# A change to a kernel

A Trainium2 kernel in Tile for eight cores. Each change is traced through the code before it is run; then its result is given, and at the end why.

## The inputs

From the reference program:

~~~python
kernel_name = 'mk_seq_preln_d1_jaxref_r8_56d71a'
_drawn_inputs = setup_float32
def setup_float32(seed: int=0):
    np.random.seed(seed)
    _w = jnp.asarray
    def _L0_attn_setup():
        import math
        import jax, jax.numpy as jnp
        import numpy as np
        B, T, H = (2, 256, 128)
        NH, WINDOW = (16, 32)
        HD = H // NH
        key = jax.random.key(0)
        ks = jax.random.split(key, 4)
        x = jax.random.normal(ks[0], (B, T, H), dtype=jnp.float32)
        W_qkv = jax.random.normal(ks[1], (H, 3 * H), dtype=jnp.float32) * (1.0 / math.sqrt(H))
        b_qkv = jnp.zeros((3 * H,), dtype=jnp.float32)
        W_out = jax.random.normal(ks[2], (H, H), dtype=jnp.float32) * (1.0 / math.sqrt(H))
        b_out = jnp.zeros((H,), dtype=jnp.float32)
        return {'x': x, 'W_qkv': W_qkv, 'b_qkv': b_qkv, 'W_out': W_out, 'b_out': b_out}
    _L0_attn_in = _L0_attn_setup()
    def _L0_ffn_setup():
        import jax, jax.numpy as jnp
        import numpy as np
        DIM = 128
        HID = 512
        E = 8
        TOPK = 2
        ALPHA = 2.0
        B, T = (1, 256)
        DOWN_SCALE = 0.01
        key = jax.random.key(0)
        ks = jax.random.split(key, 8)
        s = 1.0 / np.sqrt(DIM)
        sh = 1.0 / np.sqrt(HID)
        return {'x': jax.random.normal(ks[0], (B, T, DIM), jnp.float32), 'w_router': jax.random.uniform(ks[1], (DIM, E), jnp.float32, -s, s), 'w_up': jax.random.uniform(ks[2], (E - 1, DIM, HID), jnp.float32, -s, s), 'w_gate': jax.random.uniform(ks[3], (E - 1, DIM, HID), jnp.float32, -s, s), 'w_down': jax.random.normal(ks[4], (E - 1, HID, DIM), jnp.float32) * DOWN_SCALE, 'ws_up': jax.random.uniform(ks[5], (DIM, HID), jnp.float32, -s, s), 'ws_gate': jax.random.uniform(ks[6], (DIM, HID), jnp.float32, -s, s), 'ws_down': jax.random.normal(ks[7], (HID, DIM), jnp.float32) * DOWN_SCALE}
    _L0_ffn_in = _L0_ffn_setup()
    _d = {'L0_attn_x': _L0_attn_in['x'], 'L0_attn_W_qkv': _L0_attn_in['W_qkv'], 'L0_attn_b_qkv': _L0_attn_in['b_qkv'], 'L0_attn_W_out': _L0_attn_in['W_out'], 'L0_attn_b_out': _L0_attn_in['b_out'], 'L0_ffn_w_router': _L0_ffn_in['w_router'], 'L0_ffn_w_up': _L0_ffn_in['w_up'], 'L0_ffn_w_gate': _L0_ffn_in['w_gate'], 'L0_ffn_w_down': _L0_ffn_in['w_down'], 'L0_ffn_ws_up': _L0_ffn_in['ws_up'], 'L0_ffn_ws_gate': _L0_ffn_in['ws_gate'], 'L0_ffn_ws_down': _L0_ffn_in['ws_down']}
    _x0 = _d['L0_attn_x']
    _d['L0_attn_x'] = jax.random.normal(jax.random.fold_in(jax.random.key(0), 1), (8, 512, 128), dtype=_x0.dtype)
    del _x0
    return _d
def setup_float32(seed=0):
    import zlib
    import numpy as np
    out = dict(_drawn_inputs(seed))
    spreads = {'L0_attn_b_qkv': (0.0, 0.1), 'L0_attn_b_out': (0.0, 0.1)}
    factors = {'L0_ffn_w_router': 3.015,
     'L0_ffn_w_up': 2.869,
     'L0_ffn_w_gate': 2.977,
     'L0_ffn_w_down': 2.875}
    for name, (base, spread) in spreads.items():
        noise = np.random.default_rng([zlib.crc32(name.encode()), seed]).standard_normal(out[name].shape)
        drawn = base * np.exp(spread * noise) if base else spread * noise
        out[name] = jnp.asarray(drawn.astype(out[name].dtype))
    for name, factor in factors.items():
        out[name] = (out[name] * factor).astype(out[name].dtype)
    return out
def setup_inputs():
    return {k: jnp.asarray(v).astype(jnp.bfloat16) for k, v in setup_float32(0).items()}
~~~

## The kernel

This version passes the check below.

~~~python
import numpy as np
import ml_dtypes
import concourse.bass as bass
import concourse.tile as tile
from concourse import mybir
F32 = mybir.dt.float32
F16 = mybir.dt.float16
BF16 = mybir.dt.bfloat16
I32 = mybir.dt.int32
ACT = mybir.ActivationFunctionType
OP = mybir.AluOpType
AX = mybir.AxisListType
NEG = -1e30
def input_shard_spec():
    return {"L0_attn_x": (("core_a", "core_b", "hbm"), None, None)}
def _consts():
    p = np.arange(128)
    c = p // 32
    qq = p % 32
    k = np.arange(64)
    ident = np.eye(128)
    mask = np.where((k[None] >= qq[:, None] + 1) & (k[None] <= qq[:, None] + 32), 0.0, NEG)
    mask0 = np.where((k[None] >= 32) & (mask == 0.0), 0.0, NEG)
    irep = (qq[:, None] == np.arange(32)[None]).astype(np.float64)
    hm = ((qq[:, None] // 8) == np.arange(4)[None]).astype(np.float64)
    aneg = np.where((p % 8 == 0)[:, None], -1.0, 0.0) * np.ones((1, 64))
    tri = (p[:, None] >= p[None, :]).astype(np.float64)
    ones = np.ones((128, 128))
    iota = np.ones((128, 1)) * np.arange(256)[None]
    c16a = np.concatenate([ident, hm, aneg], axis=1).astype(np.float16)
    c16 = np.concatenate([tri, ones, iota], axis=1).astype(np.float16)
    cbf = np.concatenate([ident, mask, mask0, irep], axis=1).astype(ml_dtypes.bfloat16)
    return c16a, c16, cbf
def kernel(tc: tile.TileContext, ins: dict, outs: list) -> None:
    nc = tc.nc
    x = ins["L0_attn_x"]
    out = outs[0]
    c16a_np, c16_np, cbf_np = _consts()
    c16a_d = nc.inline_tensor(c16a_np, name="c16a")
    c16_d = nc.inline_tensor(c16_np, name="c16")
    cbf_d = nc.inline_tensor(cbf_np, name="cbf")
    from contextlib import ExitStack
    with ExitStack() as es:
        sb = es.enter_context(tc.tile_pool(name="sb", bufs=1))
        wk = es.enter_context(tc.tile_pool(name="wk", bufs=2))
        ps = es.enter_context(tc.tile_pool(name="ps", bufs=1, space=bass.MemoryType.PSUM))
        es_pro = ExitStack()
        ps_pro = es_pro.enter_context(tc.tile_pool(name="ps_pro", bufs=1, space=bass.MemoryType.PSUM))
        es_ms = ExitStack()
        es_ms.enter_context(tc.manual_schedule())
        ones32 = sb.tile([128, 16], F32, name="ones32")
        nc.vector.memset(ones32[:], 1.0)
        dummy = sb.tile([1, 2], F32, name="dummy")
        nc.scalar.activation(out=dummy[:, 0:1], in_=ones32[0:1, 0:1], func=ACT.Exp)
        xn_t = sb.tile([128, 2, 2, 128], BF16, name="x_nat")
        xr = x[0, :, :].rearrange("(h p j) d -> p h j d", h=2, p=128)
        nc.sync.dma_start(out=xn_t[:, 0, :, :], in_=xr[:, 0, :, :])
        c16a = sb.tile([128, c16a_np.shape[1]], F16, name="c16as")
        nc.scalar.dma_start(out=c16a[:], in_=c16a_d[:, :])
        nc.sync.dma_start(out=xn_t[:, 1, :, :], in_=xr[:, 1, :, :])
        wqkv = sb.tile([128, 384], BF16, name="wqkv")
        nc.sync.dma_start(out=wqkv[:], in_=ins["L0_attn_W_qkv"][:, :])
        cbf = sb.tile([128, cbf_np.shape[1]], BF16, name="cbfs")
        nc.scalar.dma_start(out=cbf[:], in_=cbf_d[:, :])
        bq3 = sb.tile([3, 128], BF16, name="bq3")
        nc.scalar.dma_start(out=bq3[:], in_=ins["L0_attn_b_qkv"][:].rearrange("(c p) -> c p", p=128))
        wout = sb.tile([128, 128], BF16, name="wout")
        nc.sync.dma_start(out=wout[:], in_=ins["L0_attn_W_out"][:, :])
        bo = sb.tile([128, 128], BF16, name="bo")
        nc.sync.dma_start(out=bo[:], in_=ins["L0_attn_b_out"][:].unsqueeze(0).to_broadcast([128, 128]))
        wr = sb.tile([128, 8], BF16, name="wr")
        nc.sync.dma_start(out=wr[:], in_=ins["L0_ffn_w_router"][:, :])
        c16 = sb.tile([128, c16_np.shape[1]], F16, name="c16s")
        nc.sync.dma_start(out=c16[:], in_=c16_d[:, :])
        wu = sb.tile([128, 8, 512], BF16, name="wu")
        wg = sb.tile([128, 8, 512], BF16, name="wg")
        wd = sb.tile([128, 8, 4, 128], BF16, name="wd")
        nc.sync.dma_start(out=wu[:, 7, :], in_=ins["L0_ffn_ws_up"][:, :])
        nc.sync.dma_start(out=wg[:, 7, :], in_=ins["L0_ffn_ws_gate"][:, :])
        for e in range(7):
            nc.sync.dma_start(out=wu[:, e, :], in_=ins["L0_ffn_w_up"][e, :, :])
            nc.sync.dma_start(out=wg[:, e, :], in_=ins["L0_ffn_w_gate"][e, :, :])
        nc.sync.dma_start(out=wd[:, 7, :, :], in_=ins["L0_ffn_ws_down"][:, :].rearrange("(j p) d -> p j d", p=128))
        for e in range(7):
            nc.sync.dma_start(out=wd[:, e, :, :], in_=ins["L0_ffn_w_down"][e, :, :].rearrange("(j p) d -> p j d", p=128))
        id16 = c16a[:, 0:128]
        hm = c16a[:, 128:132]
        aneg = c16a[:, 132:196]
        idbf = cbf[:, 0:128]
        mask = cbf[:, 128:192]
        mask0 = cbf[:, 192:256]
        irep = cbf[:, 256:288]
        tri16 = c16[:, 0:128]
        ones16 = c16[:, 128:256]
        iota16 = c16[:, 256:512]
        SC = 1.0 / np.sqrt(8.0)
        PE = nc.tensor
        mhalf = sb.tile([128, 2], F32, name="mhalf")
        nc.gpsimd.memset(mhalf[:], -0.5)
        zero = sb.tile([128, 256], BF16, name="zero")
        nc.vector.memset(zero[:], 0.0)
        xnT = sb.tile([128, 544], F16, name="xnT")
        nc.vector.memset(xnT[:, 0:32], 0.0)
        qT = sb.tile([128, 512], F16, name="qT")
        kT = sb.tile([128, 544], F16, name="kT")
        nc.vector.memset(kT[:, 0:32], 0.0)
        Qz = sb.tile([128, 4, 512], F16, name="Qz")
        Kz = sb.tile([128, 4, 544], F16, name="Kz")
        nc.vector.memset(Kz[:, :, 0:32], 0.0)
        VW = sb.tile([128, 8, 2, 16, 9], F16, name="VW")
        nc.gpsimd.memset(VW[:], 0.0)
        m16s = []
        for n in range(4):
            mt_ = sb.tile([128, 288], F16, name=f"m16_{n}")
            nc.vector.memset(mt_[:], 0.0)
            m16s.append(mt_)
        x1 = sb.tile([128, 4, 128], F32, name="x1")
        rgs, xn2s, xn2Ts, xss = [], [], [], []
        for hf in range(2):
            xn2s.append(sb.tile([128, 2, 128], F16, name=f"xn2_{hf}"))
            xn2Ts.append(sb.tile([128, 256], F16, name=f"xn2T_{hf}"))
            xss.append(sb.tile([128, 512], BF16, name=f"xs_{hf}"))
            rg = sb.tile([1, 18], I32, name=f"rg_{hf}")
            nc.vector.memset(rg[:, 15:16], -1)
            nc.vector.memset(rg[:, 16:17], 1)
            nc.vector.memset(rg[:, 17:18], 2)
            rgs.append(rg)
        mines = [sb.tile([128, 2, 128], BF16, name=f"mine{k}") for k in range(2)]
        everys = [sb.tile([128, 8, 256], BF16, name=f"every{k}") for k in range(2)]
        hmx = sb.tile([128, 4, 256], F16, name="hmx")
        bcol = sb.tile([128, 3], F32, name="bcol")
        bqs = sb.tile([128, 1], F32, name="bqs")
        xb = sb.tile([128, 4, 128], F32, name="xb")
        iota8 = sb.tile([128, 8], F32, name="iota8")
        T = {}
        def ln_stats(src, hf, nm):
            st = wk.tile([128, 2, 6], F32, name="st" + nm, tag="st" + nm)
            mv = T["mv" + nm, hf] = wk.tile([128, 2, 2], F32, name="mv" + nm, tag="mv" + nm)
            for k in range(2):
                nc.vector.bn_stats(out=st[:, k, :], in_=src[:, k, :])
            for k in range(2):
                nc.vector.bn_aggr(out=mv[:, k, :], in_=st[:, k, :])
            ve = wk.tile([128, 2], F32, name="ve" + nm, tag="ve" + nm)
            nc.vector.tensor_scalar(out=ve[:], in0=mv[:, :, 1], scalar1=1e-5, scalar2=None, op0=OP.add)
            rs = T["rs" + nm, hf] = wk.tile([128, 2], F32, name="rs" + nm, tag="rs" + nm)
            nc.gpsimd.tensor_tensor(out=rs[:], in0=ve[:], in1=mhalf[:], op=OP.pow)
        def ln_norm(src, dst, hf, nm):
            mv, rs = T["mv" + nm, hf], T["rs" + nm, hf]
            for k in range(2):
                nc.vector.tensor_scalar(out=dst[:, k, :], in0=src[:, k, :], scalar1=mv[:, k, 0:1],
                                        scalar2=rs[:, k:k + 1], op0=OP.subtract, op1=OP.mult)
        def warm(ap, n):
            for _ in range(n):
                nc.tensor.matmul(ap, lhsT=zero[:, 0:128], rhs=zero[:], start=True, stop=True)
        def p_bias():
            bps = ps.tile([128, 4], BF16, name="bps", tag="psA")
            nc.tensor.transpose(out=bps[:, 0:3], in_=bq3[:], identity=idbf[0:3, 0:3])
            nc.vector.tensor_copy(out=bcol[:], in_=bps[:, 0:3])
            nc.vector.tensor_scalar(out=bqs[:], in0=bcol[:, 0:1], scalar1=SC, scalar2=None, op0=OP.mult)
        def p_hmx():
            for g in range(4):
                nc.scalar.activation(out=hmx[:, g, :], in_=zero[:], func=ACT.Identity, bias=hm[:, g:g + 1])
        def p_norm(hf):
            xn = T["xn", hf] = wk.tile([128, 2, 128], F16, name="xn", tag="xn")
            ln_norm(xn_t[:, hf, :, :], xn, hf, "a")
        def p_T(hf):
            tp = ps.tile([128, 2, 128], F16, name="tp", tag="psA")
            for j in range(2):
                nc.tensor.transpose(out=tp[:, j, :], in_=T["xn", hf][:, j, :], identity=id16)
            nc.scalar.activation(out=xnT[:, 32 + 256 * hf:288 + 256 * hf].rearrange("d (p j) -> d j p", j=2), in_=tp[:],
                                 func=ACT.Copy)
        def p_qk(hf):
            ks = slice(32 + 256 * hf, 288 + 256 * hf)
            pk = T["pk", hf] = ps_pro.tile([128, 256], F32, name="pk", tag=f"pk{hf}")
            pq = T["pq", hf] = ps_pro.tile([128, 256], F32, name="pq", tag=f"pq{hf}")
            nc.tensor.matmul(pk[:], lhsT=wqkv[:, 128:256], rhs=xnT[:, ks], start=True, stop=True)
            nc.tensor.matmul(pq[:], lhsT=wqkv[:, 0:128], rhs=xnT[:, ks], start=True, stop=True)
        def p_q(hf):
            nc.scalar.activation(out=qT[:, 256 * hf:256 * hf + 256], in_=T["pq", hf][:], func=ACT.Identity,
                                 bias=bqs[:], scale=SC)
        def p_k(hf):
            ks = slice(32 + 256 * hf, 288 + 256 * hf)
            nc.vector.tensor_scalar(out=kT[:, ks], in0=T["pk", hf][:], scalar1=bcol[:, 1:2], scalar2=None, op0=OP.add)
        def p_kz(hf, part=None):
            lo, n = (0, 256) if part is None else (128 * part, 128)
            ks = slice(32 + 256 * hf + lo, 32 + 256 * hf + lo + n)
            nc.vector.tensor_tensor(out=Kz[:, :, ks], in0=kT[:, ks].unsqueeze(1).to_broadcast([128, 4, n]),
                                    in1=hmx[:, :, 0:n], op=OP.mult)
        def p_qz(hf):
            cs = slice(256 * hf, 256 * hf + 256)
            nc.gpsimd.tensor_tensor(out=Qz[:, :, cs], in0=qT[:, cs].unsqueeze(1).to_broadcast([128, 4, 256]), in1=hmx[:],
                                    op=OP.mult)
        def p_v(hf):
            pv = ps.tile([128, 4, 16, 8], F32, name="pv", tag="psA")
            for p4 in range(4):
                base = xnT[:, 64 * (4 * hf + p4):64 * (4 * hf + p4) + 96]
                for par in range(2):
                    nc.tensor.matmul(pv[64 * par:64 * par + 64, p4, :, :].rearrange("p a b -> p (a b)"),
                                     lhsT=base[:, 32 * par:32 * par + 64], rhs=wqkv[:, 256:384], start=True, stop=True)
            T["pv", hf] = pv
        def p_vwd(hf):
            pv = T["pv", hf]
            nc.vector.tensor_copy(out=VW[0:64, 4 * hf:4 * hf + 4, 0, :, 0:8], in_=pv[0:64])
        def p_vwa(hf):
            pv = T["pv", hf]
            nc.scalar.activation(out=VW[64:128, 4 * hf:4 * hf + 4, 1, :, 0:8], in_=pv[64:128], func=ACT.Copy)
        Ss, Ts, Mzs, PTs, Os = {}, {}, {}, {}, {}
        def scores(i, rp):
            u = Ss[i, rp] = ps_att.tile([128, 2, 512], F32, name="U", tag="U")
            for c in range(4):
                b = 4 * i + c
                mk = mask0 if b == 0 else mask
                for rl in range(2):
                    rr = slice(64 * rp + 32 * rl, 64 * rp + 32 * rl + 32)
                    o = u[32 * c:32 * c + 32, rl, 0:256].rearrange("p (g k) -> p g k", g=4)
                    nc.tensor.matmul(o, lhsT=qT[rr, 32 * b:32 * b + 32], rhs=Kz[rr, :, 32 * b:32 * b + 64],
                                     start=True, stop=False, tile_position=(rr.start, 32 * c))
                    nc.tensor.matmul(o, lhsT=irep[rr, :], rhs=mk[rr, :].unsqueeze(1).to_broadcast([32, 4, 64]),
                                     start=False, stop=True, tile_position=(rr.start, 32 * c))
        def rowmax(i, rp):
            m = m16s[2 * (i % 2) + rp]
            nc.vector.tensor_reduce(out=m[:, 0:288].rearrange("p (g x) -> p g x", x=72)[:, :, 0:64].rearrange(
                "p g (r y) -> p r g y", y=32)[:, :, :, 0], in_=Ss[i, rp][:, :, 0:256].rearrange("p r (g k) -> p r g k", g=4),
                axis=AX.X, op=OP.max)
        def maxT(i, rp):
            u = Ss[i, rp]
            hp = slice(64 * rp, 64 * rp + 64)
            for g in range(4):
                nc.tensor.matmul(u[hp, g // 2, 128 * (g % 2):128 * (g % 2) + 128],
                                 lhsT=m16s[2 * (i % 2) + rp][:, 64 * g:64 * g + 64], rhs=id16, start=True, stop=True,
                                 tile_position=(0, 64 * rp))
            mz = Mzs[i, rp] = wk.tile([128, 4, 128], F16, name="Mz", tag=f"Mz{rp}")
            nc.scalar.activation(out=mz[hp, :, :].rearrange("p (b g) q -> p b (g q)", b=2), in_=u[hp, :, 0:256], func=ACT.Copy)
        def scoresT(i, rp):
            u = Ss[i, rp]
            if (i // 2) not in PTs:
                PTs[i // 2] = wk.tile([128, 2, 4, 2, 4, 32], F16, name="PT", tag="PT")
            for prl in range(2):
                for par in range(2):
                    c = 2 * prl + par
                    b = 4 * i + c
                    mk = mask0 if b == 0 else mask
                    for rl in range(2):
                        rr = slice(64 * rp + 32 * rl, 64 * rp + 32 * rl + 32)
                        o = u[64 * par:64 * par + 64, rl, 256 + 128 * prl:384 + 128 * prl].rearrange("p (g q) -> p g q", g=4)
                        tp_ = (rr.start, 64 * par)
                        nc.tensor.matmul(o, lhsT=kT[rr, 32 * b:32 * b + 64], rhs=Qz[rr, :, 32 * b:32 * b + 32],
                                         start=True, stop=False, tile_position=tp_)
                        nc.tensor.matmul(o, lhsT=mk[rr, :], rhs=irep[rr, :].unsqueeze(1).to_broadcast([32, 4, 32]),
                                         start=False, stop=False, tile_position=tp_)
                        nc.tensor.matmul(o, lhsT=aneg[rr, :], rhs=Mzs[i, rp][rr, :, 32 * c:32 * c + 32],
                                         start=False, stop=True, tile_position=tp_)
            nc.scalar.activation(out=PTs[i // 2][:, i % 2, 2 * rp:2 * rp + 2, :, :, :].rearrange("p r a g q -> p r (a g q)"),
                                 in_=u[:, :, 256:512], func=ACT.Exp)
        def pv_(i):
            hf, il = i // 2, i % 2
            if il == 0:
                Os[hf] = ps.tile([128, 2, 16, 9], F32, name="O", tag="psB")
            for a in range(2):
                p4 = 2 * il + a
                for h in range(16):
                    nc.tensor.matmul(Os[hf][32 * p4:32 * p4 + 32, :, h, :],
                                     lhsT=PTs[hf][:, il, h // 4, a, h % 4, :],
                                     rhs=VW[:, 4 * hf + p4, :, h, :], start=True, stop=True, tile_position=(0, 32 * p4))
        def t_norm(hf):
            O = Os[hf]
            rec = wk.tile([128, 2, 16], F32, name="rec", tag="rec")
            nc.vector.reciprocal(out=rec[:], in_=O[:, :, :, 8])
            On = T["On", hf] = wk.tile([128, 2, 16, 8], F16, name="On", tag="On")
            nc.vector.tensor_tensor(out=On[:].rearrange("p a h d -> p (a h) d"),
                                    in0=O[:, :, :, 0:8].rearrange("p a h d -> p (a h) d"),
                                    in1=rec[:].rearrange("p a h -> p (a h)").unsqueeze(2).to_broadcast([128, 32, 8]),
                                    op=OP.mult)
        def t_T(hf):
            ot = ps.tile([128, 2, 128], F16, name="ot", tag="ps" + "AB"[hf])
            for par in range(2):
                nc.tensor.transpose(out=ot[:, par, :], in_=T["On", hf][:, par, :, :].rearrange("p h d -> p (h d)"), identity=id16)
            OT = T["OT", hf] = wk.tile([128, 256], F16, name="OT", tag="OT")
            nc.scalar.activation(out=OT[:].rearrange("f (a b q) -> f b a q", a=4, b=2),
                                 in_=ot[:].rearrange("f b (a q) -> f b a q", a=4), func=ACT.Identity, bias=bcol[:, 2:3])
        def t_out(hf):
            op_ = ps.tile([128, 2, 128], F32, name="op", tag="ps" + "AB"[hf])
            for j in range(2):
                nc.tensor.matmul(op_[:, j, :], lhsT=T["OT", hf][:].rearrange("f (p j) -> f j p", j=2)[:, j, :], rhs=wout[:],
                                 start=True, stop=True)
            T["op", hf] = op_
        def t_x1(hf):
            op_ = T["op", hf]
            nc.vector.tensor_tensor(out=x1[:, 2 * hf:2 * hf + 2, :], in0=op_[:], in1=xb[:, 2 * hf:2 * hf + 2, :], op=OP.add)
            ln_stats(x1[:, 2 * hf:2 * hf + 2, :], hf, "b")
        def t_xn2(hf):
            ln_norm(x1[:, 2 * hf:2 * hf + 2, :], xn2s[hf], hf, "b")
        def t_tp2(hf):
            tp2 = ps.tile([128, 2, 128], F16, name="tp2", tag="ps" + "AB"[hf])
            for j in range(2):
                nc.tensor.transpose(out=tp2[:, j, :], in_=xn2s[hf][:, j, :], identity=id16)
            nc.scalar.activation(out=xn2Ts[hf][:], in_=tp2[:].rearrange("d j p -> d (j p)"), func=ACT.Copy)
            nc.scalar.activation(out=xss[hf][:, 0:256], in_=tp2[:].rearrange("d j p -> d (j p)"), func=ACT.Copy)
        def r_top(hf):
            lg = ps.tile([128, 2, 8], F32, name="lg", tag="ps" + "AB"[hf])
            for j in range(2):
                nc.tensor.matmul(lg[:, j, :], lhsT=xn2Ts[hf][:, 128 * j:128 * j + 128], rhs=wr[:], start=True, stop=True)
            mx = wk.tile([128, 2, 8], F32, name="mx", tag="mx")
            ix = wk.tile([128, 2, 8], mybir.dt.uint32, name="ix", tag="ix")
            for j in range(2):
                nc.vector.max(out=mx[:, j, :], in_=lg[:, j, :])
            for j in range(2):
                nc.vector.max_index(out=ix[:, j, :], in_max=mx[:, j, :], in_values=lg[:, j, :])
            oh = T["oh", hf] = wk.tile([128, 8, 2], F16, name="oh", tag="oh")
            nc.vector.tensor_tensor(out=oh[:].rearrange("p e j -> p j e"), in0=iota8[:].unsqueeze(1).to_broadcast([128, 2, 8]),
                                    in1=ix[:, :, 0:1].to_broadcast([128, 2, 8]), op=OP.is_equal)
            ls = T["ls", hf] = wk.tile([128, 2, 8], F32, name="ls", tag="ls")
            nc.vector.tensor_tensor(out=ls[:], in0=lg[:], in1=mx[:, :, 0:1].to_broadcast([128, 2, 8]), op=OP.subtract)
        def r_slots(hf):
            oh = T["oh", hf]
            TR = ps.tile([128, 2, 16], F32, name="TR", tag="ps" + "AB"[hf])
            ohf = oh[:].rearrange("p e j -> p (e j)")
            nc.tensor.matmul(TR[:, 0, :], lhsT=ones16, rhs=ohf, start=True, stop=True)
            nc.tensor.matmul(TR[:, 1, :], lhsT=tri16, rhs=ohf, start=True, stop=True)
            incl = wk.tile([128, 8, 2], F32, name="incl", tag="incl")
            nc.vector.tensor_tensor_scan(out=incl[:].rearrange("p e j -> p (e j)"), data0=ones32[:], data1=TR[:, 0, :],
                                         initial=0.0, op0=OP.mult, op1=OP.add)
            rg = rgs[hf]
            cnt = wk.tile([1, 8], F32, name="cnt", tag="cnt")
            st = wk.tile([1, 8], F32, name="st_", tag="st_")
            g1 = wk.tile([1, 8], F32, name="g1", tag="g1")
            st2 = wk.tile([1, 8], F32, name="st2", tag="st2")
            posr = wk.tile([128, 8, 2], F32, name="posr", tag="posr")
            posm = wk.tile([128, 8, 2], F32, name="posm", tag="posm")
            pos = T["pos", hf] = wk.tile([128, 2], F32, name="pos", tag="pos")
            perm = wk.tile([128, 2, 256], F16, name="perm", tag="perm")
            nc.vector.tensor_reduce(out=cnt[:], in_=TR[0:1, 0, :].rearrange("p (e j) -> p e j", j=2), axis=AX.X, op=OP.add)
            nc.vector.tensor_tensor(out=posr[:].rearrange("p e j -> p (e j)"), in0=incl[:].rearrange("p e j -> p (e j)"),
                                    in1=TR[:, 1, :], op=OP.subtract)
            nc.vector.tensor_tensor(out=st[:], in0=incl[0:1, :, 1], in1=cnt[:], op=OP.subtract)
            nc.vector.tensor_tensor(out=posm[:], in0=posr[:], in1=oh[:], op=OP.mult)
            nc.vector.tensor_scalar(out=g1[:], in0=cnt[:], scalar1=1.0, scalar2=None, op0=OP.min)
            nc.vector.tensor_scalar(out=rg[:, 0:8], in0=cnt[:], scalar1=1.0, scalar2=None, op0=OP.max)
            nc.vector.tensor_reduce(out=pos[:], in_=posm[:].rearrange("p e j -> p j e"), axis=AX.X, op=OP.add)
            nc.vector.scalar_tensor_tensor(out=st2[:], in0=st[:], scalar=255.0, in1=g1[:], op0=OP.add, op1=OP.mult)
            nc.vector.tensor_scalar(out=perm[:, 0, :], in0=iota16, scalar1=pos[:, 0:1], scalar2=None, op0=OP.is_equal)
            nc.vector.tensor_scalar(out=rg[:, 8:15], in0=st2[:, 0:7], scalar1=1.0, scalar2=None, op0=OP.add)
            nc.vector.tensor_scalar(out=perm[:, 1, :], in0=iota16, scalar1=pos[:, 1:2], scalar2=None, op0=OP.is_equal)
            T["perm", hf] = perm
        def r_xp(hf):
            perm = T["perm", hf]
            xp = ps.tile([128, 256], F32, name="xp", tag="ps" + "AB"[hf])
            for j in range(2):
                nc.tensor.matmul(xp[:], lhsT=xn2s[hf][:, j, :], rhs=perm[:, j, :], start=(j == 0), stop=(j == 1))
            nc.scalar.activation(out=xss[hf][:, 256:512], in_=xp[:], func=ACT.Copy)
        def r_regs(hf):
            rg = rgs[hf]
            _, vals = nc.values_load_multi_w_load_instructions(
                rg[:], engines=[mybir.EngineType.PE], min_val=-1, max_val=512,
                skip_runtime_bounds_check_because="counts and starts of 256 slots, at most 511 by construction")
            vm1, v1, v2 = vals[15], vals[16], vals[17]
            sr = [PE.shape_register(8 * hf + i) for i in range(8)]
            shp = [[(v1, vals[e]), (vals[8 + e], v2), (v1, v1), (v1, v1)] for e in range(7)]
            shp.append([(vm1, vals[7]), (v1, v1), (v1, v1), (v1, v1)])
            PE.move_shape(sr[4:8], shp[4:8])
            PE.move_shape(sr[0:4], shp[0:4])
            T["sr", hf] = sr
        def r_soft(hf):
            th = wk.tile([128, 16], F32, name="th", tag="th")
            nc.scalar.activation(out=th[:], in_=T["ls", hf][:].rearrange("p j e -> p (j e)"), func=ACT.Tanh, scale=0.5)
            den = wk.tile([128, 16], F32, name="den", tag="den")
            nc.scalar.activation(out=den[:], in_=th[:], func=ACT.Copy, scale=-1.0, bias=1.0)
            T["den", hf] = den
        def r_soft2(hf):
            rden = wk.tile([128, 16], F32, name="rden", tag="rden")
            nc.vector.reciprocal(out=rden[:], in_=T["den", hf][:])
            esum = wk.tile([128, 2], F32, name="esum", tag="esum")
            nc.vector.tensor_reduce(out=esum[:], in_=rden[:].rearrange("p (j e) -> p j e", j=2), axis=AX.X, op=OP.add)
            es4 = wk.tile([128, 2], F32, name="es4", tag="es4")
            nc.vector.tensor_scalar(out=es4[:], in0=esum[:], scalar1=-4.0, scalar2=None, op0=OP.add)
            p2 = T["p2", hf] = wk.tile([128, 2], F32, name="p2", tag="p2")
            nc.vector.reciprocal(out=p2[:], in_=es4[:])
        def r_soft3(hf):
            p2 = T["p2", hf]
            permp = wk.tile([128, 2, 256], BF16, name="permp", tag="permp")
            for j in range(2):
                nc.vector.tensor_scalar(out=permp[:, j, :], in0=iota16, scalar1=T["pos", hf][:, j:j + 1], scalar2=p2[:, j:j + 1],
                                        op0=OP.is_equal, op1=OP.mult)
            T["permp", hf] = permp
        def r_soft4(hf):
            permp = T["permp", hf]
            ptp = ps.tile([128, 2, 256], BF16, name="ptp", tag="ps" + "AB"[hf])
            for j in range(2):
                for sblk in range(2):
                    nc.tensor.transpose(out=ptp[:, sblk, 128 * j:128 * j + 128],
                                        in_=permp[:, j, 128 * sblk:128 * sblk + 128], identity=idbf)
            permT = T["permT", hf] = wk.tile([128, 2, 256], BF16, name="permT", tag="permT")
            nc.scalar.activation(out=permT[:], in_=ptp[:], func=ACT.Copy)
        def rev(ap):
            return ap[:, ::-1]
        def f_chunk(hf, c):
            sr, xs = T["sr", hf], xss[hf]
            if c == 0:
                T["h", hf] = wk.tile([128, 4, 512], BF16, name="h", tag="h")
            h = T["h", hf]
            G = ps_f.tile([128, 512], F32, name="G", tag="G")
            U = ps_f.tile([128, 512], F32, name="Up", tag="Up")
            for m in range(2):
                W = wg if m == 0 else wu
                bank = (G, U)[m][:]
                nc.tensor.matmul(rev(bank[:, 256:512]).shape_from_register(sr[7]), lhsT=W[:, 7, 128 * c:128 * c + 128],
                                 rhs=rev(zero[:]).shape_from_register(sr[7]), start=True, stop=True)
                for e in range(7):
                    nc.tensor.matmul(bank.shape_from_register(sr[e]), lhsT=W[:, e, 128 * c:128 * c + 128],
                                     rhs=xs[:].shape_from_register(sr[e]), start=True, stop=True)
                nc.tensor.matmul(bank[:, 0:256], lhsT=W[:, 7, 128 * c:128 * c + 128], rhs=xs[:, 0:256], start=True, stop=True)
            sg = wk.tile([128, 512], BF16, name="sg", tag="sg")
            nc.scalar.activation(out=sg[:], in_=G[:], func=ACT.Silu)
            T["gu", hf, c] = (sg, U)
        def f_h(hf, c):
            h = T["h", hf]
            sg, U = T["gu", hf, c]
            nc.vector.tensor_tensor(out=h[:, c, :], in0=sg[:], in1=U[:], op=OP.mult)
        def f_down(hf, c):
            sr, h = T["sr", hf], T["h", hf]
            if c == 0:
                yT = T["yT", hf] = ps_f.tile([128, 512], F32, name="yT", tag="yT", bufs=1)
                T["po", hf] = ps_f.tile([128, 2, 128], F32, name="po", tag="po", bufs=1)
                nc.tensor.matmul(rev(yT[:, 256:512]).shape_from_register(sr[7]), lhsT=wd[:, 7, 0, :],
                                 rhs=rev(zero[:]).shape_from_register(sr[7]), start=True, stop=False, skip_group_check=True)
            yT, po = T["yT", hf], T["po", hf]
            for e in range(7):
                nc.tensor.matmul(yT[:].shape_from_register(sr[e]), lhsT=wd[:, e, c, :],
                                 rhs=h[:, c, :].shape_from_register(sr[e]), start=False, stop=(c == 3), skip_group_check=True)
            for j in range(2):
                nc.tensor.matmul(po[:, j, :], lhsT=h[:, c, 128 * j:128 * j + 128], rhs=wd[:, 7, c, :],
                                 start=(c == 0 and j == 0), stop=False, skip_group_check=True)
        def f_out(hf):
            yT, po = T["yT", hf], T["po", hf]
            ysT = wk.tile([128, 256], BF16, name="ysT", tag="ysT")
            nc.scalar.activation(out=ysT[:], in_=yT[:, 256:512], func=ACT.Copy)
            yp = ps.tile([128, 2, 128], BF16, name="yp", tag="ps" + "AB"[hf])
            for sblk in range(2):
                nc.tensor.transpose(out=yp[:, sblk, :], in_=ysT[:, 128 * sblk:128 * sblk + 128], identity=idbf)
            ys = wk.tile([128, 2, 128], BF16, name="ys", tag="ys")
            nc.vector.tensor_copy(out=ys[:], in_=yp[:])
            for j in range(2):
                for sblk in range(2):
                    nc.tensor.matmul(po[:, j, :], lhsT=T["permT", hf][:, sblk, 128 * j:128 * j + 128], rhs=ys[:, sblk, :],
                                     start=False, stop=(sblk == 1), skip_group_check=True)
            nc.vector.tensor_tensor(out=mines[hf][:], in0=po[:], in1=x1[:, 2 * hf:2 * hf + 2, :], op=OP.add)
        wrm = ps.tile([128, 512], F32, name="wrm", tag="psB")
        def w_(k):
            warm(wrm[:, 0:256], k)
        def send(hf):
            ev, mn = everys[hf], mines[hf]
            with tc.collective(replica_groups=[list(range(8))], shared_outs=[ev[:]], sems=1) as cc:
                (recv,) = cc.sems
                cc.remote_dma_broadcast_einops(ev[:], mn[:].rearrange("p k d -> p (k d)"), remote_sem=recv, repeat="R p f -> S p R f")
                cc.wait_inc(recv, 16, acquire=[ev[:]])
        def store(hf):
            for k in range(2):
                eng = (nc.sync, nc.scalar)[k]
                eng.dma_start(out=out[4 * k:4 * k + 4, 256 * hf:256 * hf + 256, :].rearrange("r (p j) d -> p r (j d)", p=128),
                              in_=everys[hf][:, 4 * k:4 * k + 4, :])
        w_(18)
        p_hmx()
        ln_stats(xn_t[:, 0, :, :], 0, "a")
        ln_stats(xn_t[:, 1, :, :], 1, "a")
        nc.gpsimd.memset(VW[0:64, :, 0, :, 8:9], 1.0)
        nc.gpsimd.memset(VW[64:128, :, 1, :, 8:9], 1.0)
        p_norm(0); p_T(0)
        p_bias(); p_norm(1)
        w_(3)
        p_qk(0); p_q(0); p_k(0); p_T(1); p_kz(0, 0); p_qz(0)
        p_v(0)
        p_qk(1); p_q(1)
        w_(4)
        es_pro.close()
        es_att = ExitStack()
        ps_att = es_att.enter_context(tc.tile_pool(name="ps_att", bufs=3, space=bass.MemoryType.PSUM))
        U = [(i, rp) for i in range(4) for rp in range(2)]
        def unit_top(n):
            scores(*U[n]); rowmax(*U[n])
        scores(*U[0]); p_k(1); rowmax(*U[0])
        scores(*U[1]); p_kz(0, 1); rowmax(*U[1])
        p_qz(1)
        w_(6)
        maxT(*U[0])
        maxT(*U[1]); w_(2); unit_top(2); w_(2); scoresT(*U[0])
        p_kz(1); p_vwa(0)
        nc.gpsimd.tensor_tensor(out=xb[:], in0=xn_t[:].rearrange("p h j d -> p (h j) d"),
                                in1=bo[:].unsqueeze(1).to_broadcast([128, 4, 128]), op=OP.add)
        w_(2); maxT(*U[2]); w_(2); unit_top(3); w_(2); scoresT(*U[1])
        p_vwd(0)
        w_(2); maxT(*U[3]); unit_top(4); scoresT(*U[2]); pv_(0); p_v(1)
        nc.vector.tensor_copy(out=iota8[:], in_=iota16[:, 0:8])
        p_vwd(1)
        maxT(*U[4]); p_vwa(1); unit_top(5); scoresT(*U[3])
        maxT(*U[5]); unit_top(6); scoresT(*U[4]); pv_(1)
        t_norm(0)
        maxT(*U[6]); unit_top(7); scoresT(*U[5]); t_T(0)
        maxT(*U[7]); scoresT(*U[6]); t_out(0); t_x1(0); pv_(2)
        scoresT(*U[7])
        nc.scalar.activation(out=dummy[:, 1:2], in_=ones32[0:1, 0:1], func=ACT.Silu)
        t_xn2(0); t_tp2(0)
        pv_(3); t_norm(1); t_T(1); r_top(0); t_out(1); r_slots(0); t_x1(1); r_xp(0); r_regs(0)
        r_soft(0)
        es_att.close()
        ps_f = es.enter_context(tc.tile_pool(name="ps_f", bufs=2, space=bass.MemoryType.PSUM))
        t_xn2(1)
        f_chunk(0, 0); t_tp2(1); f_h(0, 0); f_chunk(0, 1)
        r_top(1); f_h(0, 1); f_down(0, 0); r_slots(1); f_chunk(0, 2); r_xp(1)
        r_regs(1)
        f_h(0, 2); r_soft2(0); r_soft3(0); f_down(0, 1); f_chunk(0, 3); f_h(0, 3); r_soft4(0); f_down(0, 2)
        f_chunk(1, 0); r_soft(1); f_h(1, 0); f_down(0, 3); f_out(0); send(0); f_chunk(1, 1); f_h(1, 1); f_down(1, 0); r_soft2(1); r_soft3(1)
        f_chunk(1, 2); f_h(1, 2); f_down(1, 1); r_soft4(1); f_chunk(1, 3); f_h(1, 3); f_down(1, 2); f_down(1, 3)
        f_out(1)
        send(1)
        store(0)
        store(1)
        es_ms.close()
~~~

## The check

Each version is built for the chip and then run in the instruction-level simulator with its race detector on. The run must end, and the outputs must be finite and agree with the reference within bounds. A version can fail by a data race, a semaphore race, a deadlock, NaN or inf, wrong values, a read of memory that it has not written, or a refusal by the build. The simulator fills memory that was never written with NaN and refuses most reads of bytes that still belong to an earlier tile. Tile gives a tile its slot at its first write; tiles of one tag take their slots in the order in which the code first writes them, while other ready work may be reordered; a deadlock over slots is found when the kernel is built. The race detector takes semaphore waits and drains, with what follows from them, as order. Queue order serves between TensorE's matmuls and transposes, except in the row-tile case below; on another engine it does not order a compute instruction's write after an earlier compute instruction's read, whatever the distance. It also counts as data races, when nothing orders them, two engines on one PSUM bank and 32-partition quadrant, reads included; two matmuls from different row tiles of one tiling mode into one bank and quadrant; and two Pool instructions in which different Q7 cores both read or both write the same 16 partitions, the cores being counted from each operand's start partition. A wait on an engine's compute instruction covers its earlier compute instructions. Most reads of SBUF or PSUM bytes last written under another tensor's name are refused, padding included.

## Change 1, to the kernel above

~~~diff
--- before.py
+++ after.py
@@ -44,6 +44,8 @@
         sb = es.enter_context(tc.tile_pool(name="sb", bufs=1))
         wk = es.enter_context(tc.tile_pool(name="wk", bufs=2))
         ps = es.enter_context(tc.tile_pool(name="ps", bufs=1, space=bass.MemoryType.PSUM))
+        es_s0 = ExitStack()
+        ps_s0 = es_s0.enter_context(tc.tile_pool(name="ps_s0", bufs=1, space=bass.MemoryType.PSUM))
         es_pro = ExitStack()
         ps_pro = es_pro.enter_context(tc.tile_pool(name="ps_pro", bufs=1, space=bass.MemoryType.PSUM))
         es_ms = ExitStack()
@@ -110,8 +112,8 @@
         VW = sb.tile([128, 8, 2, 16, 9], F16, name="VW")
         nc.gpsimd.memset(VW[:], 0.0)
         m16s = []
-        for n in range(4):
-            mt_ = sb.tile([128, 288], F16, name=f"m16_{n}")
+        for n in range(2):
+            mt_ = sb.tile([128, 544], F16, name=f"m16_{n}")
             nc.vector.memset(mt_[:], 0.0)
             m16s.append(mt_)
         x1 = sb.tile([128, 4, 128], F32, name="x1")
@@ -204,54 +206,59 @@
         def p_vwa(hf):
             pv = T["pv", hf]
             nc.scalar.activation(out=VW[64:128, 4 * hf:4 * hf + 4, 1, :, 0:8], in_=pv[64:128], func=ACT.Copy)
-        Ss, Ts, Mzs, PTs, Os = {}, {}, {}, {}, {}
-        def scores(i, rp):
-            u = Ss[i, rp] = ps_att.tile([128, 2, 512], F32, name="U", tag="U")
-            for c in range(4):
-                b = 4 * i + c
-                mk = mask0 if b == 0 else mask
-                for rl in range(2):
-                    rr = slice(64 * rp + 32 * rl, 64 * rp + 32 * rl + 32)
-                    o = u[32 * c:32 * c + 32, rl, 0:256].rearrange("p (g k) -> p g k", g=4)
-                    nc.tensor.matmul(o, lhsT=qT[rr, 32 * b:32 * b + 32], rhs=Kz[rr, :, 32 * b:32 * b + 64],
-                                     start=True, stop=False, tile_position=(rr.start, 32 * c))
-                    nc.tensor.matmul(o, lhsT=irep[rr, :], rhs=mk[rr, :].unsqueeze(1).to_broadcast([32, 4, 64]),
-                                     start=False, stop=True, tile_position=(rr.start, 32 * c))
-        def rowmax(i, rp):
-            m = m16s[2 * (i % 2) + rp]
-            nc.vector.tensor_reduce(out=m[:, 0:288].rearrange("p (g x) -> p g x", x=72)[:, :, 0:64].rearrange(
-                "p g (r y) -> p r g y", y=32)[:, :, :, 0], in_=Ss[i, rp][:, :, 0:256].rearrange("p r (g k) -> p r g k", g=4),
-                axis=AX.X, op=OP.max)
-        def maxT(i, rp):
-            u = Ss[i, rp]
-            hp = slice(64 * rp, 64 * rp + 64)
-            for g in range(4):
-                nc.tensor.matmul(u[hp, g // 2, 128 * (g % 2):128 * (g % 2) + 128],
-                                 lhsT=m16s[2 * (i % 2) + rp][:, 64 * g:64 * g + 64], rhs=id16, start=True, stop=True,
-                                 tile_position=(0, 64 * rp))
-            mz = Mzs[i, rp] = wk.tile([128, 4, 128], F16, name="Mz", tag=f"Mz{rp}")
-            nc.scalar.activation(out=mz[hp, :, :].rearrange("p (b g) q -> p b (g q)", b=2), in_=u[hp, :, 0:256], func=ACT.Copy)
-        def scoresT(i, rp):
-            u = Ss[i, rp]
-            if (i // 2) not in PTs:
-                PTs[i // 2] = wk.tile([128, 2, 4, 2, 4, 32], F16, name="PT", tag="PT")
-            for prl in range(2):
-                for par in range(2):
-                    c = 2 * prl + par
+        Ss, Mzs, PTs, Os = {}, {}, {}, {}
+        def scores(i):
+            u = Ss[i] = (ps_s0 if i % 2 == 0 else ps_att).tile([128, 2, 512], F32, name="S", tag="S")
+            for rp in range(2):
+                if rp == 1:
+                    w_(1)
+                for c in range(4):
                     b = 4 * i + c
                     mk = mask0 if b == 0 else mask
                     for rl in range(2):
                         rr = slice(64 * rp + 32 * rl, 64 * rp + 32 * rl + 32)
-                        o = u[64 * par:64 * par + 64, rl, 256 + 128 * prl:384 + 128 * prl].rearrange("p (g q) -> p g q", g=4)
-                        tp_ = (rr.start, 64 * par)
-                        nc.tensor.matmul(o, lhsT=kT[rr, 32 * b:32 * b + 64], rhs=Qz[rr, :, 32 * b:32 * b + 32],
-                                         start=True, stop=False, tile_position=tp_)
-                        nc.tensor.matmul(o, lhsT=mk[rr, :], rhs=irep[rr, :].unsqueeze(1).to_broadcast([32, 4, 32]),
-                                         start=False, stop=False, tile_position=tp_)
-                        nc.tensor.matmul(o, lhsT=aneg[rr, :], rhs=Mzs[i, rp][rr, :, 32 * c:32 * c + 32],
-                                         start=False, stop=True, tile_position=tp_)
-            nc.scalar.activation(out=PTs[i // 2][:, i % 2, 2 * rp:2 * rp + 2, :, :, :].rearrange("p r a g q -> p r (a g q)"),
-                                 in_=u[:, :, 256:512], func=ACT.Exp)
+                        o = u[32 * c:32 * c + 32, rl, 256 * rp:256 * rp + 256].rearrange("p (g k) -> p g k", g=4)
+                        nc.tensor.matmul(o, lhsT=qT[rr, 32 * b:32 * b + 32], rhs=Kz[rr, :, 32 * b:32 * b + 64],
+                                         start=True, stop=False, tile_position=(rr.start, 32 * c))
+                        nc.tensor.matmul(o, lhsT=irep[rr, :], rhs=mk[rr, :].unsqueeze(1).to_broadcast([32, 4, 64]),
+                                         start=False, stop=True, tile_position=(rr.start, 32 * c))
+        def rowmax(i):
+            m = m16s[i % 2]
+            o = m[:].rearrange("p (g x) -> p g x", x=136)[:, :, 0:128].rearrange("p g (s r y) -> p r s g y", s=2, r=2)[:, :, :, :, 0]
+            nc.vector.tensor_reduce(out=o, in_=Ss[i][:].rearrange("p r (s g k) -> p r s g k", s=2, g=4), axis=AX.X, op=OP.max)
+        def maxT(i):
+            u = Ss[i]
+            for g in range(4):
+                nc.tensor.matmul(u[:, 0, 128 * g:128 * g + 128], lhsT=m16s[i % 2][:, 128 * g:128 * g + 128], rhs=id16,
+                                 start=True, stop=True)
+            mz = Mzs[i] = wk.tile([128, 4, 128], F16, name="Mz", tag="Mz")
+            nc.scalar.activation(out=mz[:].rearrange("p g q -> p (g q)"), in_=u[:, 0, :], func=ACT.Copy)
+        def scoresT(i):
+            u = ps_att.tile([128, 2, 512], F32, name="T", tag="T")
+            if (i // 2) not in PTs:
+                PTs[i // 2] = wk.tile([128, 2, 4, 2, 4, 32], F16, name="PT", tag="PT")
+            for rp in range(2):
+                if rp == 1:
+                    w_(1)
+                for prl in range(2):
+                    for par in range(2):
+                        c = 2 * prl + par
+                        b = 4 * i + c
+                        mk = mask0 if b == 0 else mask
+                        for rl in range(2):
+                            rr = slice(64 * rp + 32 * rl, 64 * rp + 32 * rl + 32)
+                            cc = 256 * rp + 128 * prl
+                            o = u[64 * par:64 * par + 64, rl, cc:cc + 128].rearrange("p (g q) -> p g q", g=4)
+                            tp_ = (rr.start, 64 * par)
+                            nc.tensor.matmul(o, lhsT=kT[rr, 32 * b:32 * b + 64], rhs=Qz[rr, :, 32 * b:32 * b + 32],
+                                             start=True, stop=False, tile_position=tp_)
+                            nc.tensor.matmul(o, lhsT=mk[rr, :], rhs=irep[rr, :].unsqueeze(1).to_broadcast([32, 4, 32]),
+                                             start=False, stop=False, tile_position=tp_)
+                            nc.tensor.matmul(o, lhsT=aneg[rr, :], rhs=Mzs[i][rr, :, 32 * c:32 * c + 32],
+                                             start=False, stop=True, tile_position=tp_)
+            nc.scalar.activation(
+                out=PTs[i // 2][:, i % 2, :, :, :, :].rearrange("p (s r) a g q -> p r s (a g q)", s=2),
+                in_=u[:].rearrange("p r (s x) -> p r s x", s=2), func=ACT.Exp)
         def pv_(i):
             hf, il = i // 2, i % 2
             if il == 0:
@@ -464,44 +471,39 @@
         ln_stats(xn_t[:, 1, :, :], 1, "a")
         nc.gpsimd.memset(VW[0:64, :, 0, :, 8:9], 1.0)
         nc.gpsimd.memset(VW[64:128, :, 1, :, 8:9], 1.0)
-        p_norm(0); p_T(0)
-        p_bias(); p_norm(1)
+        p_norm(0); p_T(0); p_norm(1)
         w_(3)
-        p_qk(0); p_q(0); p_k(0); p_T(1); p_kz(0, 0); p_qz(0)
+        p_qk(0); p_bias(); p_q(0); p_k(0); p_T(1); p_kz(0, 0); p_qz(0)
         p_v(0)
+        w_(3)
+        scores(0)
         p_qk(1); p_q(1)
+        p_kz(0, 1); p_k(1)
         w_(4)
         es_pro.close()
         es_att = ExitStack()
-        ps_att = es_att.enter_context(tc.tile_pool(name="ps_att", bufs=3, space=bass.MemoryType.PSUM))
-        U = [(i, rp) for i in range(4) for rp in range(2)]
-        def unit_top(n):
-            scores(*U[n]); rowmax(*U[n])
-        scores(*U[0]); p_k(1); rowmax(*U[0])
-        scores(*U[1]); p_kz(0, 1); rowmax(*U[1])
+        ps_att = es_att.enter_context(tc.tile_pool(name="ps_att", bufs=1, space=bass.MemoryType.PSUM))
+        rowmax(0); w_(4); scores(1)
+        p_vwa(0)
+        maxT(0)
         p_qz(1)
-        w_(6)
-        maxT(*U[0])
-        maxT(*U[1]); w_(2); unit_top(2); w_(2); scoresT(*U[0])
-        p_kz(1); p_vwa(0)
+        rowmax(1)
+        w_(3); scoresT(0)
+        p_kz(1); p_vwd(0); p_v(1)
         nc.gpsimd.tensor_tensor(out=xb[:], in0=xn_t[:].rearrange("p h j d -> p (h j) d"),
                                 in1=bo[:].unsqueeze(1).to_broadcast([128, 4, 128]), op=OP.add)
-        w_(2); maxT(*U[2]); w_(2); unit_top(3); w_(2); scoresT(*U[1])
-        p_vwd(0)
-        w_(2); maxT(*U[3]); unit_top(4); scoresT(*U[2]); pv_(0); p_v(1)
+        maxT(1); scores(2); rowmax(2); scoresT(1); pv_(0)
         nc.vector.tensor_copy(out=iota8[:], in_=iota16[:, 0:8])
-        p_vwd(1)
-        maxT(*U[4]); p_vwa(1); unit_top(5); scoresT(*U[3])
-        maxT(*U[5]); unit_top(6); scoresT(*U[4]); pv_(1)
+        p_vwd(1); p_vwa(1)
+        maxT(2); scores(3); rowmax(3); scoresT(2); pv_(1)
         t_norm(0)
-        maxT(*U[6]); unit_top(7); scoresT(*U[5]); t_T(0)
-        maxT(*U[7]); scoresT(*U[6]); t_out(0); t_x1(0); pv_(2)
-        scoresT(*U[7])
+        maxT(3); t_T(0); scoresT(3); t_out(0); t_x1(0); pv_(2)
         nc.scalar.activation(out=dummy[:, 1:2], in_=ones32[0:1, 0:1], func=ACT.Silu)
         t_xn2(0); t_tp2(0)
         pv_(3); t_norm(1); t_T(1); r_top(0); t_out(1); r_slots(0); t_x1(1); r_xp(0); r_regs(0)
         r_soft(0)
         es_att.close()
+        es_s0.close()
         ps_f = es.enter_context(tc.tile_pool(name="ps_f", bufs=2, space=bass.MemoryType.PSUM))
         t_xn2(1)
         f_chunk(0, 0); t_tp2(1); f_h(0, 0); f_chunk(0, 1)
~~~

### Trace

1. The diff, hunk by hunk.
- Pools: a new PSUM pool `ps_s0`, `bufs=1`, is opened before `ps_pro`.
- `m16s`: two tiles of [128, 544] F16 replace four of [128, 288].
- `scores(i)`: both `rp` halves go into one tile `S` [128, 2, 512] F32, from `ps_s0` for even `i` and `ps_att` for odd `i`, with `w_(1)` between the halves.
- `rowmax(i)`, `maxT(i)`: one reduce and four full-array matmuls per `i`, with one `Mz` tag.
- `scoresT(i)`: its own tile `T` from `ps_att`, `w_(1)` between the halves, and one Exp.
- Body: `p_bias` moves after `p_qk(0)`, `scores(0)` moves before `es_pro.close()`, `ps_att` gets `bufs=1`, the unit order is rewritten, and `es_s0.close()` is added.

2. PSUM space. `ps` holds tags psA and psB, one bank each. `ps_s0` takes 2 banks for `S`. `ps_pro` takes pk0, pq0, pk1 and pq1, 4 banks. The sum is 8 of 8. After `es_pro.close()`, `ps_att` holds `S` (2 banks) and `T` (2 banks), again 8. After both closes, `ps_f` takes G 2, Up 2, yT 1 and po 1, and 2 + 6 = 8. Space closes.

3. `m16s` indexing. The output column is 136g + 64s + 32r, with s = rp and r = rl. For g=0: 0, 32, 64, 96. For g=3: 408, 440, 472, 504, inside 544 and inside the last lhsT slice 384..512. Within slice g the value lands on row 8g + 64s + 32r. Could a neighbour leak in? For g=3 the neighbour g=2 ends at 272+96=368, below 384. For g=1, g=0 ends at 96, below 128. So each block has its own rows, and `aneg`, which is -1 at `p % 8 == 0`, sees a nonzero value only at row 8g of each quadrant. The memset covers all 544 columns. The arithmetic closes.

4. Reduce operands. The input `"p r (s g k) -> p r s g k"` is contiguous over 1024 elements; the output has r, s, g steps 32, 64 and 136 with counts 2, 2 and 4. Is that too many dimensions? The Trainium skill's SBUF page gives an operand a 4-D layout with partitions carried separately. The input has four free dims and the output three, so it fits. The Exp output `(s r) a g q -> p r s (a g q)` has three free dims.

5. Row tiles. In `scores`, rp=0, rl=0 (rows 0) and rp=1, rl=0 (rows 64) both write bank 0 of `S`, all four quadrants. rl=1 goes to bank 1, so neighbours within one half are in different banks. The new `w_(1)` is a 128-row matmul between the halves, occupying every row group; it is evidently there to separate them. The Trainium skill says two TensorE writes from different row tiles into one bank are unsafe, and does not say in so many words that a full-array matmul between them orders them. This stays a possible race, and it makes the target of `w_` worth following.

6. What `w_` writes. `wrm = ps.tile([128, 512], F32, name="wrm", tag="psB")`, and `w_(k)` calls `warm(wrm[:, 0:256], k)`. `wrm` is a tile of tag psB in pool `ps`, `bufs=1`: one slot. The other tiles of psB are `O` in `pv_` (`Os[hf] = ps.tile([128, 2, 16, 9], F32, name="O", tag="psB")` at even `i`) and later the hf=1 tiles `ot`, `op`, `tp2` and so on. So `wrm` holds the slot until its last accessor finishes, and `O` can only be first written after that.

7. Where the last `w_` stood before. In the passing body the last one is `w_(2); maxT(*U[3]); unit_top(4); scoresT(*U[2]); pv_(0)`, before `pv_(0)`; neither `scores` nor `scoresT` called `w_`. The slot was therefore free for `O` when `pv_(0)` came.

8. The new order of calls, by hand:
- `w_(18)`, `w_(3)`, `w_(3)`, `scores(0)` [w_], `w_(4)`, `w_(4)`, `scores(1)` [w_], `w_(3)`, `scoresT(0)` [w_]: all before `O`.
- `maxT(1); scores(2)` [w_]`; rowmax(2); scoresT(1)` [w_]`; pv_(0)`: the first write of `Os[0]`.
- `maxT(2); scores(3)` [w_]`; rowmax(3); scoresT(2)` [w_]`; pv_(1)`.
- `maxT(3); t_T(0); scoresT(3)` [w_].
Three matmuls into `wrm` thus follow the first write of `Os[0]`: in `scores(3)`, `scoresT(2)` and `scoresT(3)`.

9. Can `Os[0]` get the slot in spite of that? Its first write is the h=0 matmul of `pv_(0)` on TensorE. It needs the release of `wrm`, which depends on all accessors of `wrm`, the last being the `w_(1)` in `scoresT(3)`. That matmul sits later in the same TensorE program, and `tc.manual_schedule()` is open over the body, so program order is kept. Could reordering rescue it by moving the three `w_(1)` ahead? Manual scheduling rules that out. The slot wait of `pv_(0)` therefore stands ahead of the instruction it waits for. With one psB slot there is no alternative place for `O`.

10. Would the three late writes be taken as a fresh `wrm`? No: `wrm` is created once, and `w_` always uses that same handle, so they are accessors of the one tile. They are not a mere overwrite of `O` either, since `O` never obtains the slot.

11. Remaining orders, briefly. `scores(0)` reads `Kz` columns 0..160, written by the memset and `p_kz(0, 0)`; `scores(1)` reads 128..288, completed by `p_kz(0, 1)`. `scores(2)` reads 256..416, with `p_kz(1)` before it. `p_bias` precedes `p_q(0)` and `p_k(0)`, the first readers of `bqs` and `bcol`. `scores(2)` reuses the `ps_s0` slot after the copy in `maxT(0)`; `T` of `scoresT(1)` follows the Exp of `scoresT(0)`. psA: `pv` of hf 0 is read by `p_vwa(0)` and `p_vwd(0)`, both before `p_v(1)`. `w_` and `ps_att` are bound before their first use. These close.

12. Weighing. The row-tile separation of step 5 is only a possible race and needs a run. The cycle of steps 8 and 9 holds on every schedule and is met while the kernel is built: `pv_(0)` waits for psB, which `wrm` keeps until `scoresT(3)`, behind `pv_(0)` on TensorE. The forecast is a slot deadlock.

Verdict before the run: it deadlocks (chance of passing: 4 in 100).

### Result

The version deadlocked.

~~~text
concourse.bass_interp.DeadlockException: Deadlock detected!
Tile O_545 (needed by I-546, InstMatmult from kernel.py::269) is waiting for a slot of tag 'psB' of pool 'ps' (bufs=1); all of that tag's slots are held by wrm_203.
If the tiles on a line above must be live at the same time, raise bufs= for their tag or give some of them another tag.
Core 0, ins I-547, InstMatmult from kernel.py::269 deadlocked waiting for instruction I-546, InstMatmult from kernel.py::269 to start in instruction I-547
Core 0, ins I-548, InstMatmult from kernel.py::269 deadlocked waiting for instruction I-547, InstMatmult from kernel.py::269 to start in instruction I-548
Core 0, ins I-550, InstMatmult from kernel.py::269 deadlocked waiting for instruction I-548, InstMatmult from kernels/tile_own_3
~~~

## Trying a fix

Steps 6 to 9 found it: O_545, needed by I-546 in `pv_(0)`, waits for psB's one slot, held by wrm_203. Three `w_(1)` calls inside `scores` and `scoresT` come later. The separators need a target outside `wrm`.

~~~diff
--- before.py
+++ after.py
@@ -212,5 +212,5 @@
             for rp in range(2):
                 if rp == 1:
-                    w_(1)
+                    warm(u[:, 0, 256:512], 1)
                 for c in range(4):
                     b = 4 * i + c
@@ -240,5 +240,5 @@
             for rp in range(2):
                 if rp == 1:
-                    w_(1)
+                    warm(u[:, 0, 256:512], 1)
                 for prl in range(2):
                     for par in range(2):
~~~

The last access of `wrm` becomes the `w_(3)` before `scoresT(0)`, so `O` gets psB. The separator stays a full-array matmul. It fills 256 columns that the rp=1 groups then overwrite with `start=True`; the finished rp=0 data in columns 0 to 255 stay. No bank is added. The remaining risk is whether such a matmul orders the row tiles, in bank 1 as well as bank 0. That is likely, but the deadlock hid it. Chance of passing: 80 in 100.

The patched version failed with a data race.

~~~text
concourse.bass_interp.WorkerRaceCondition: Worker process crashed during simulation: 1 (exit code 1), 2 (exit code 1), 3 (exit code 1), 4 (exit code 1), 5 (exit code 1), 6 (exit code 1), 7 (exit code 1), 8 (exit code 1)
Worker 1 raised bass_rust.PsumBankConflict: PSUM bank conflict (core 0): PE WRITE(S_289) and the earlier PE WRITE(S_289) both use PSUM bank 2, partitions 0-31, and nothing orders them: the earlier instruction is PE instruction #82 and engine PE is only synchronized with PE instructions through #56. PSUM collision: two Tensor Engine matmuls from different row tiles (stationary operands at SBUF partitions 0 and 64, tiling mode 32x32) write the same PSUM bank quadrant (partitions 0-31 and 0-31) without ordering. The PE array runs different row tiles of one tiling mode concurrently; on trn2 this i [cut]
[cut]
~~~

### A second try, on top of the first

The first fault is gone; its patch fell short on step 5's row tiles. On core 0 two PE writes to S_289 use bank 2, partitions 0-31, from stationary rows 0 and 64. Nothing orders them: the earlier is #82, PE is synchronized only through #56, and the rest is cut. `o` picks its bank by `rl`, so rp=0 and rp=1 share it. The full-array matmul between the halves brings no semaphore wait. Change 1 put both halves in one tile; `scoresT` has the same slip. A repair can make PE wait for the first half through another engine. A Vector copy that reads column 128, written by the half's last group, and writes column 256, overwritten by the second half's first group, does so in both banks. It keeps the joint tile, reduce and Exp.

~~~diff
--- before.py
+++ after.py
@@ -212,5 +212,5 @@
             for rp in range(2):
                 if rp == 1:
-                    warm(u[:, 0, 256:512], 1)
+                    nc.vector.tensor_copy(out=u[:, :, 256:257], in_=u[:, :, 128:129])
                 for c in range(4):
                     b = 4 * i + c
@@ -240,5 +240,5 @@
             for rp in range(2):
                 if rp == 1:
-                    warm(u[:, 0, 256:512], 1)
+                    nc.vector.tensor_copy(out=u[:, :, 256:257], in_=u[:, :, 128:129])
                 for prl in range(2):
                     for par in range(2):
~~~

The copy depends on the last rp=0 matmul, and the first rp=1 matmul overwrites bytes the copy wrote. The two waits order all row-tile pairs, and a wait covers earlier matmuls. Column 256 is rewritten with `start=True`, so values stay. No slot or bank is added, and all that the copy needs is issued earlier. The risk left is another fault later in the new order that the race hid; slot reuse and bank sharing traced by hand show none. Chance of passing: 87 in 100.

The patched version passed the check.

The run confirms that both faults are gone under the check; the patched version was not run on a chip. Taking the late calls off `wrm` ended the deadlock, and real waits cure the race. It gives up the full-array separators, and each second half on TensorE now waits for a Vector copy. Splitting `rowmax` and the Exp by `rp` could bring a like wait, at the cost of the joint calls. The copy in `scoresT` was not tested alone; the printed part of the race message names only `S`.

## Why change 1 failed

The rule of the first fault, from the stated slot rules: a slot of a tag with `bufs=1` passes to the next tile only when the previous tile's last access is done. In the passing kernel the last `w_(2)` stands before `maxT(*U[3])`, ahead of `pv_(0)`, and neither `scores` nor `scoresT` called `w_`.

The rule of the second, from the check's text and the Trainium skill's PSUM page: two matmuls from different row tiles of one tiling mode may not write one bank and quadrant at the same time, and software has to order them. Queue order does not serve there, and the check took no order from a full-array matmul in the queue between them either. Before the change each `rp` had its own `U` tile, and a reused slot was written only after its readers, on other engines, had finished. Within one half `rl` chose the bank, so rows 32 apart never met.

Both separators had to leave `wrm`: a patch of `scores` alone would leave the late calls in `scoresT(2)` and `scoresT(3)`, and a patch of `scoresT` alone the one in `scores(3)` (not run).

On a chip. The build stops while the instructions are being ordered, so no program exists and nothing reaches a chip.

The trace in hindsight. Steps 6 to 9 decided the deadlock. Step 9's "Manual scheduling rules that out" rests on a guess, since the behaviour of `manual_schedule` is not printed; the message confirms only that no order was found. Step 12's claim that the cycle "holds on every schedule" goes further than that: it rests on the same guess. The doubt of step 5 was the second fault, which the first one hid because the build stopped before any race could be seen. The first try kept a full-array matmul between the halves of `scores`, and the race showed that the check takes no order from it; whether it would keep them apart on a chip was not shown. The patched version passes with a wait through the Vector engine in its place.

To carry over. When a helper that writes a long-lived scratch tile is called from new places, list every call after the first write of the next tile of that tag. With `bufs=1` and the calls kept behind that write in program order, as here with `tc.manual_schedule()` open over the body, one late call is enough for a slot deadlock. When matmuls from different row tiles of one tiling mode write one bank and quadrant, look also for a wait or drain between them; another matmul in the queue is not one.
